# A change to a kernel

A Trainium2 kernel in raw Bass. Each change is traced through the code before it is run; then its result is given, and at the end why.

## The inputs

From the reference program:

~~~python
kernel_name = 'mk_prb_d4_jaxref_r8_e42a52'
~~~

The reference program's inputs, by name, type and shape:

~~~text
L0_attn_x: float32 [4, 512, 256]
L0_attn_A: float32 [256, 64]
L0_attn_B: float32 [256, 64]
L0_attn_C_w: float32 [256, 256]
L0_attn_C_b: float32 [256]
L0_attn_D_w: float32 [256, 256]
L0_attn_D_b: float32 [256]
L0_attn_log_delta: float32 [256]
L0_ffn_in_gamma: float32 [256]
L0_ffn_in_beta: float32 [256]
L0_ffn_agg_w: float32 [256, 256]
L0_ffn_agg_b: float32 [256]
L0_ffn_pn_gamma: float32 [256]
L0_ffn_pn_beta: float32 [256]
L0_ffn_d1_w: float32 [256, 1024]
L0_ffn_d1_b: float32 [1024]
L0_ffn_d2_w: float32 [1024, 256]
L0_ffn_d2_b: float32 [256]
L0_ffn_bc_w: float32 [256, 256]
L0_ffn_bc_b: float32 [256]
L0_ffn_gate_w: float32 [256, 256]
L0_ffn_gate_b: float32 [256]
L0_ffn_out_gamma: float32 [256]
L0_ffn_out_beta: float32 [256]
L1_ffn_gate_w: float32 [32, 256]
L1_ffn_gate_b: float32 [32]
L1_ffn_w_gate: float32 [32, 256, 128]
L1_ffn_b_gate: float32 [32, 128]
L1_ffn_w_up: float32 [32, 256, 128]
L1_ffn_b_up: float32 [32, 128]
L1_ffn_w_down: float32 [32, 128, 256]
L1_ffn_b_down: float32 [32, 256]
L2_attn_Wq: float32 [256, 1024]
L2_attn_Wk: float32 [256, 1024]
L2_attn_Wv: float32 [256, 2048]
L2_attn_Wg: float32 [256, 2048]
L2_attn_Ws: float32 [256, 1024]
L2_attn_Wo: float32 [2048, 256]
L2_attn_g_norm_weight: float32 [128]
L2_ffn_ln1_w: float32 [256]
L2_ffn_ln2_w: float32 [256]
L2_ffn_kv_d_w: float32 [256, 64]
L2_ffn_q_d_w: float32 [256, 64]
L2_ffn_k_u_w: float32 [64, 128]
L2_ffn_v_u_w: float32 [64, 256]
L2_ffn_q_u_w: float32 [64, 128]
L2_ffn_rope_k_w: float32 [256, 128]
L2_ffn_rope_q_w: float32 [64, 128]
L2_ffn_o_w: float32 [256, 256]
L2_ffn_sh_gate: float32 [256, 128]
L2_ffn_sh_up: float32 [256, 128]
L2_ffn_sh_down: float32 [128, 256]
L2_ffn_r_gate: float32 [7, 256, 128]
L2_ffn_r_up: float32 [7, 256, 128]
L2_ffn_r_down: float32 [7, 128, 256]
L2_ffn_router_w: float32 [256, 7]
L2_ffn_router_b: float32 [7]
L3_attn_qkv: float32 [256, 768]
L3_attn_o_proj: float32 [256, 256]
L3_attn_gamma: float32 [256]
L3_attn_beta: float32 [256]
L3_ffn_gate_w: float32 [256, 8]
L3_ffn_w0: float32 [8, 256, 512]
L3_ffn_w1: float32 [8, 256, 512]
L3_ffn_wo: float32 [8, 512, 256]
L3_ffn_decoder_segment_ids: int32 [4, 256]
L3_ffn_decoder_positions: int32 [4, 256]
~~~

## The kernel

This version passes the check below. Parts that the changes do not touch are left out, as marked.

~~~python
from contextlib import ExitStack
import numpy as np
import concourse.bass as bass
from concourse import mybir
F32 = mybir.dt.float32
ALU = mybir.AluOpType
ACT = mybir.ActivationFunctionType
AX = mybir.AxisListType
P = 128
ROW = 260
B, T, D = 4, 512, 256
TOK = B * T
# ... lines 13 to 18 stand in the diff
C_KEYS = C_COUNT + 32
C_SPARE = C_KEYS + 2
# ... lines 21 to 27 left out
class Steps:
    def __init__(self, eng, sem, base=0, total=None):
        self.eng, self.sem, self.base, self.total, self.n = eng, sem, base, total, 0
    def __call__(self, instruction):
        instruction.then_inc(self.sem, 1)
        self.n += 1
        self.eng.wait_ge(self.sem, self.base + self.n)
    def close(self):
        assert self.total is None or self.n == self.total, self.n
# ... lines 37 to 39 left out
class Stage:
    def __init__(self, nc, keep, scope, name):
        self.nc, self.keep, self.scope, self.name = nc, keep, scope, name
    def sem(self, name):
        handle = self.nc.alloc_semaphore(name=f"{self.name}_{name}")
        self.keep.append(handle)
        return handle
    def sb(self, name, shape):
        return self.scope.enter_context(self.nc.sbuf_tensor(f"{self.name}_{name}", shape, F32))
# ... lines 49 to 52 left out
    def ps(self, name, shape):
        return self.scope.enter_context(self.nc.psum_tensor(f"{self.name}_{name}", shape, F32))
class Split:
    def __init__(self, hi, lo):
        self.hi, self.lo = hi, lo
# ... lines 58 to 61 left out
        ins = pe.matmul(out, a, b, start=start and k == 0, stop=stop and k == 2, **kw)
# ... lines 63 to 77 left out
def col_group(t, g, p):
    return t[:].rearrange("d c (g q p) -> d c g q p", q=P, p=2)[:, :, g, :, p]
def setup(nc, st, core, dram, zeros, out_T, also_load):
    sem = st.sem
# ... lines 82 to 115 left out
    do(eng.scalar_tensor_tensor(out=var[:], in0=raw[:, :, 2], scalar=4.0 / D, in1=var[:],
                                op0=ALU.mult, op1=ALU.add))
    do(eng.scalar_tensor_tensor(out=var[:], in0=raw[:, :, 5], scalar=4.0 / D, in1=var[:],
                                op0=ALU.mult, op1=ALU.add))
# ... lines 120 to 124 left out
class Normalise:
    BANKS = 4
    BY_DVE = 0
    def __init__(self, st, core, src, tok_out, out_T, eps, rms=False, gain=None, shift=None, also_load=None, ring=4,
                 turned=None, parts=2, row=None, banks=None):
        self.core, self.src, self.tok_out, self.out_T, self.eps, self.rms = core, src, tok_out, out_T, eps, rms
        self.gain, self.shift, self.also_load, self.ring, self.parts = gain, shift, also_load, ring, parts
        self.PER = TILES // parts
        self.raw = st.sb("raw", [P, TILES, 6])
# ... lines 134 to 139 left out
            self.turned = st.ps("turned", [P, self.BANKS, 512]) if turned is None else turned
            banks = [self.turned[:, k, :] for k in range(self.BANKS)]
        self.banks = banks
# ... lines 143 to 145 left out
        self.rows_ready, self.rows_turned, self.rows_taken = (
            st.sem("rows_ready"), st.sem("rows_turned"), st.sem("rows_taken"))
        self.taken_by_dve = st.sem("taken_by_dve")
        self.n_gain = (gain is not None) + (shift is not None)
        self.do = None
    def row_of(self, t):
        return self.tok_out[:, t, :] if self.tok_out is not None else self.row[t % self.ring]
    def bank(self, t):
        return self.banks[t % len(self.banks)]
    def of(self, part):
        return range(part * self.PER, (part + 1) * self.PER)
    def sync(self, sp):
        for k, w in enumerate((self.gain, self.shift)):
            if w is not None:
                sp.dma_start(self.gs[:, k, :], in_chunks(w), allow_slow_non_contiguous=True).then_inc(self.gain_in, 16)
        if self.also_load is not None:
            self.also_load(sp)
    def part_stats(self, dve, part):
        raw, tiles = self.raw, slice(part * self.PER, (part + 1) * self.PER)
        if self.do is None:
            self.do = Steps(dve, self.dve_step)
        do = self.do
# ... lines 168 to 179 left out
        do(dve.scalar_tensor_tensor(out=x, in0=raw[:, tiles, 2], scalar=4.0 / D, in1=x, op0=ALU.mult, op1=ALU.add))
        do(dve.scalar_tensor_tensor(out=x, in0=raw[:, tiles, 5], scalar=4.0 / D, in1=x, op0=ALU.mult, op1=ALU.add))
# ... lines 182 to 198 left out
    def part_rows(self, dve, part):
        for t in self.of(part):
            self.tile_row(dve, t)
    def vector(self, dve):
        for part in range(self.parts):
            self.part_stats(dve, part)
        for part in range(self.parts):
            self.part_rows(dve, part)
    def part_power(self, pool, part):
        tiles = slice(part * self.PER, (part + 1) * self.PER)
        pool.wait_ge(self.var_ready, part + 1)
        pool.tensor_tensor(self.rstd[:, tiles], self.var[:, tiles], self.core.consts[:, C_HALF:C_HALF + self.PER],
                           ALU.pow).then_inc(self.rstd_ready, 1)
    def gpsimd(self, pool):
        for part in range(self.parts):
            self.part_power(pool, part)
    def tile_turn(self, pe, t):
        pe.wait_ge(self.rows_ready, t + 1)
        before, by_act = t - len(self.banks), TILES - self.BY_DVE
        if before >= by_act:
            pe.wait_ge(self.taken_by_dve, before - by_act + 1)
        elif before >= 0:
            pe.wait_ge(self.rows_taken, before + 1)
        for c in range(DC):
            ins = pe.transpose(self.bank(t)[:, c * P:(c + 1) * P], self.row_of(t)[:, c * P:(c + 1) * P], self.core.ident)
        ins.then_inc(self.rows_turned, 1)
    def tensor(self, pe, behind=None):
        for t in range(TILES):
            self.tile_turn(pe, t)
            if behind is not None and t >= 2:
                pe.wait_ge(self.rows_taken, t - 1)
                behind(t - 2)
        if behind is not None:
            for t in range(TILES - 2, TILES):
                pe.wait_ge(self.rows_taken, t + 1)
                behind(t)
    def tile_out(self, act, t):
        act.wait_ge(self.rows_turned, t + 1)
        out, turned = col_group(self.out_T, t // 2, t % 2), self.bank(t)[:, 0:D]
# ... lines 238 to 246 left out
        ins.then_inc(self.rows_taken, 1)
# ... lines 248 to 256 left out
    def last_tiles_out(self, dve):
        dve.wait_ge(self.gain_in, 16 * self.n_gain)
        for t in range(TILES - self.BY_DVE, TILES):
            dve.wait_ge(self.rows_turned, t + 1)
            out = col_group(self.out_T, t // 2, t % 2)
            for c in range(DC):
                ins = dve.tensor_scalar(out[:, c, :], self.bank(t)[:, c * P:(c + 1) * P], self.gs[:, 0, c:c + 1],
# ... lines 264 to 302 stand in the diff
        block.vector(n.vector)
        block.gpsimd(n.gpsimd)
        block.tensor(n.tensor)
        block.scalar(n.scalar)
class MixWeights:
    HIDDEN = 1024
    def __init__(self, st, dram):
        self.dram, HC = dram, self.HIDDEN // P
        self.c, self.d, self.g, self.agg, self.bc = (st.sb(n, [P, DC, D]) for n in ("w_c", "w_d", "w_g", "w_agg", "w_bc"))
        self.up, self.down = st.sb("w1", [P, DC, self.HIDDEN]), st.sb("w2", [P, HC, D])
        self.cols, self.b1, self.rows = st.sb("cols", [P, 5, DC]), st.sb("b1", [B, self.HIDDEN]), st.sb("rows", [B, 6, D])
        self.ab, self.out_norm = st.sb("ab", [P, 2, DC, 64]), st.sb("out_norm", [P, 2, D])
        self.proj_in, self.small_in, self.agg_in, self.mlp_in, self.out_in = (st.sem(n) for n in (
            "proj_w_in", "small_in", "agg_w_in", "mlp_w_in", "out_norm_in"))
        self.SMALL = 16 * 14
    def load(self, sp):
        dram = self.dram
# ... lines 320 to 335 left out
def layer0_mix(nc, st, core, w, gsT, gateT, last_rows, also_store):
    sem = st.sem
    HC = w.HIDDEN // P
    KS = 4
    cols, rows, ab = w.cols, w.rows, w.ab
# ... lines 341 to 344 left out
    raw, mean, var, rstd = st.sb("traw", [B, 6]), st.sb("tmean", [B, 1]), st.sb("tvar", [B, 1]), st.sb("trstd", [B, 1])
# ... lines 346 to 348 left out
    turned, hidden_turned, to_all, out_rows = pS[:, 0:DC * B], pS[:, 8:8 + HC * B], pS[:, 48:48 + DC * B], pS[0:B, 256:512]
# ... lines 350 to 557 left out
    sem = st.sem
# ... lines 559 to 562 left out
    raw = st.sb("raw", [P, TILES, 6])
# ... lines 564 to 630 left out
            def add(t):
                dve.wait_ge(s["gained"], t + 1)
                dve.wait_ge(s["rstd_ready"], t // HALF + 1)
                dve.wait_ge(s["x_added"], t + 1)
                dve.scalar_tensor_tensor(out=core.x[:, t, :], in0=y[:, t, :], scalar=rstd[:, t:t + 1],
                                         in1=core.x[:, t, :], op0=ALU.mult, op1=ALU.add).then_inc(s["added"], 1)
# ... lines 637 to 642 left out
class Attention1:
    HD, H2, PAD = 16, 8, 32
    def __init__(self, st, core, slots, bank4):
        HD, H2, PAD = self.HD, self.H2, self.PAD
        self.core, self.slots = core, slots
        self.keys, self.e = st.sb("keys", [P, 2, DC, P]), st.sb("e", [P, 2, H2, P])
        self.vals, self.sums = st.sb("vals", [P, 2, H2, PAD]), st.sb("sums", [P, 2, DC, P])
        self.inv, self.part = st.sb("inv", [P, 2, H2]), st.sb("part", [P, 2, H2, HD])
        self.ps = bank4[:].rearrange("q j (p c k) -> q j p c k", p=2, c=DC)
        self.po = st.ps("out", [P, 2, 2, DC, P])
        (self.ones, self.keys_ready, self.vals_ready, self.scores_ready, self.exp_ready, self.masked, self.summed,
         self.sums_copied, self.out_ready, self.inv_ready, self.scaled, self.tile_done) = (st.sem(n) for n in (
             "ones keys_ready vals_ready scores_ready exp_ready masked summed sums_copied out_ready inv_ready scaled "
             "tile_done").split())
    def own(self, t, p):
        return t.rearrange("q (h two d) -> q h two d", two=2, d=self.HD)[:, :, p, :]
    def sync(self, sp):
        self.slots.load_rest(sp)
    def gpsimd(self, pool):
        pool.memset(self.vals[:], 1.0).then_inc(self.ones, 1)
    SENT = 8
# ... lines 664 to 668 left out
        def scores(g, p, first=False):
# ... lines 670 to 693 left out
        scores(0, 0, first=True)
# ... lines 695 to 707 left out
        core, HD = self.core, self.HD
# ... lines 709 to 744 left out
        core, HD, H2 = self.core, self.HD, self.H2
# ... lines 746 to 772 left out
class AbcWeights:
    WQ, WV = 3 * DC * P, 3 * DC * P + 2 * DC * 2 * P
    WC = WV + 2 * D
    def __init__(self, st, dram, raw):
        self.dram, self.PV = dram, 2 * P
        self.raw, self.parts = raw, st.sb_parts("w", [P, 2, self.WC])
        self.arrived, self.hi_ready, self.split = [st.sem("w0_in"), st.sem("w1_in")], st.sem("w_hi"), st.sem("w_split")
# ... lines 780 to 785 left out
    def load(self, sp, slot, hp):
        for k, n in enumerate(("Ws", "Wq", "Wk")):
            sp.dma_start(self.qks(self.raw, slot)[:, k, :, :],
                         in_chunks(self.dram["L2_attn_" + n])[:, :, bass.ds(hp * P, P)]
                         ).then_inc(self.arrived[slot], 16)
        for k, n in enumerate(("Wv", "Wg")):
            sp.dma_start(self.vg(self.raw, slot)[:, k, :, :],
                         in_chunks(self.dram["L2_attn_" + n])[:, :, bass.ds(hp * self.PV, self.PV)]
                         ).then_inc(self.arrived[slot], 16)
        sp.dma_start(self.out(self.raw, slot), in_chunks(self.dram["L2_attn_Wo"])[:, bass.ds(hp * 2, 2), :]
                     ).then_inc(self.arrived[slot], 16)
# ... lines 797 to 803 stand in the diff
    PER = 2 * B
    ROUNDS = HP // 2
    ones = core.consts[:, C_ONE:C_ONE + 1].to_broadcast([P, T])
    w_raw, w_in_parts, w_out, w_qks, w_vg, load = w.raw, w.parts, w.out, w.qks, w.vg, w.load
# ... lines 808 to 811 left out
    v, gate = (st.sb(n, [P, 2, NCH, PV]) for n in ("v", "gate"))
    sm, am = st.sb("sm", [P, 2, NCH, P]), st.sb("am", [P, 2, NCH, P])
# ... lines 814 to 819 left out
    on = st.sb("on", [P, 2, NCH, DV])
# ... lines 821 to 825 left out
    pc = st.ps("pc", [P, T])
# ... lines 827 to 839 left out
    BEFORE = {"s": ("gate_ready", 2, 0, 0), "k": ("k_tok_ready", 1, 0, 0), "q": ("hv_step", 3, 0, 0),
              "v0": ("s_clipped", 1, 1, 1), "v1": ("k_copied", 1, 1, 1), "g0": ("q_copied", 1, 1, 1),
              "g1": ("v_copied", 2, 1, 1), "kt": ("v_copied", 2, 2, 1), "et": ("gate_ready", 2, 1, 1)}
    per_unit = {"v_copied": 2, "gate_ready": 2, "hv_step": 3, "v_ready": 2, "g_ready": 2, "tanh_ready": 2, "r_ready": 2}
    def bank(name):
# ... lines 845 to 850 stand in the diff
    heads8 = lambda a: a.rearrange("t c (h m) -> t (c h) m", h=2)
    def gated_by(k):
        return gate[:, k % 2].rearrange("t c (h v) -> t c h v", h=2)
# ... lines 854 to 857 left out
    def rounds(eng, unit):
        for u in range(ROUNDS * PER):
            unit(u, u % PER, u == 0, u == ROUNDS * PER - 1)
    with nc.Block() as block:
        @block.sync
# ... lines 863 to 868 stand in the diff
                    load(sp, slot, i * 2 + slot)
            rn.sync(sp)
# ... lines 871 to 873 left out
        def _(pool):
            def rest_of_weights(slot, n):
                pool.wait_ge(w_hi, n)
                pool.tensor_tensor(w_in_parts.lo[:, slot, :], w_raw[:, slot, :],
                                   w_in_parts.hi[:, slot, :].bitcast(F32), ALU.subtract).then_inc(w_split, B)
            def unit(u, k, first, last):
# ... lines 880 to 889 left out
                pool.wait_ge(s["gate_ready"], 2 * (u + 1))
# ... lines 891 to 896 stand in the diff
        def _(pe):
            def ring_free(name, u):
                by, per, step, own = BEFORE[name]
                if own or u:
                    pe.wait_ge(s[by], per * u + step)
# ... lines 902 to 924 left out
            def turn(fill, src, need, done, u):
# ... lines 926 to 929 left out
                ins.then_inc(s[done], 1)
            def scores(u, k):
# ... lines 932 to 935 left out
                for c in range(NCH):
                    for h in range(2):
                        rows, cols = slice(DK * h, DK * h + DK), slice(c * P, (c + 1) * P)
                        ins = pe.matmul(pst[:, h, c, :], kT[rows, k % 2, cols], qT[rows, k % 2, cols],
                                        start=True, stop=True)
                ins.then_inc(s["scores_ready"], 1)
# ... lines 942 to 947 stand in the diff
                    for h in range(2):
                        m = slice(DK * h, DK * h + DK)
                        ins = pe.matmul(pc[m, c * DK:(c + 1) * DK], k_tok[:, k % 2, c, m], e_tok[:, k % 2, c, m],
# ... lines 951 to 1032 left out
            def unit(u, k, first, last):
# ... lines 1034 to 1046 left out
                if not first:
                    emit(u - 1, (k - 1) % PER)
                project("g0")
# ... lines 1050 to 1056 stand in the diff
            pe.wait_ge(s["gate_ready"], 2 * HP * B)
            for t in rn.of(0):
                rn.tile_turn(pe, t)
# ... lines 1060 to 1064 left out
        def _(act):
            act.preload_act_table(ACT.Exp)
            act.wait_ge(s["once_in"], 16)
            def split_weights(slot, loads):
                act.wait_ge(w_in[slot], loads)
                act.activation(w_in_parts.hi[:, slot, :], w_raw[:, slot, :], ACT.Copy).then_inc(w_hi, B)
            def copy(ready, n, out, in_, done, **kw):
                act.wait_ge(s[ready], n)
                act.activation(out, in_, ACT.Copy, **kw).then_inc(s[done], 1)
# ... lines 1074 to 1089 left out
            def emit(u):
                act.wait_ge(s["o_turned"], u + 1)
                act.activation(oT.hi[:], pde[:], ACT.Copy, scale=gnorm[:, 0:1]).then_inc(s["oT_ready"], 1)
            def unit(u, k, first, last):
                n, kn = u + 1, (k + 1) % PER
                if not last:
                    project_e(n, kn)
                    project_q(n, kn)
                if not first:
                    emit(u - 1)
                if not last:
                    project_v(n, kn, 0)
                act.wait_ge(s["logit_step"], 2 * (u + 1))
                act.activation(ex[:], lg[:], ACT.Exp).then_inc(s["ex_ready"], 1)
                if not last:
                    project_v(n, kn, 1)
# ... lines 1106 to 1112 stand in the diff
                        i = h * NCH + c
                        act.activation(sq[:, h, c, :], pov[:, h, c, :], ACT.Square, accum_out=ms[:, i:i + 1]
# ... lines 1115 to 1132 left out
        def _(dve):
# ... lines 1134 to 1188 left out
            def split_out(u):
                dve.wait_ge(s["oT_ready"], u + 1)
                dve.scalar_tensor_tensor(out=oT.lo[:], in0=pde[:], scalar=gnorm[:, 0:1], in1=oT.hi[:].bitcast(F32),
                                         op0=ALU.mult, op1=ALU.subtract).then_inc(s["oT_split"], 1)
            def emit(u, k):
                dve.wait_ge(s["y_ready"], u + 1)
                b = k % B
                x = core.x[:, 4 * b:4 * b + 4, :]
# ... lines 1197 to 1202 stand in the diff
                if not last:
                    project_s(n, kn)
                if not first:
# ... lines 1206 to 1213 left out
                dve.tensor_tensor(lgT[:], pc[:], rT[:, k % 2], ALU.mult).then_inc(s["lgT_ready"], 1)
# ... lines 1215 to 1228 left out
                do.close()
                dve.tensor_tensor(heads8(wt[:]), heads8(ex[:]), den[:].unsqueeze(2).to_broadcast([P, 8, DK]),
# ... lines 1231 to 1242 stand in the diff
                    rn.part_rows(dve, 0)
                mean_square(u)
            project_s(0, 0)
            project_k(0, 0)
            project_c(0, 0)
            project_r(0, 0, 0)
# ... lines 1249 to 1254 stand in the diff
            split_out(HP * B - 1)
            rn.part_rows(dve, 1)
            emit(HP * B - 1, PER - 1)
class Attention2Weights:
    def __init__(self, st, dram, row):
        LAT = 64
        at = 0
# ... lines 1262 to 1277 left out
    def load(self, sp):
        for dst, src in self.loads:
            sp.dma_start(dst, src).then_inc(self.loaded, 16)
def layer2_attention(nc, st, core, dram, aT, w, also_load):
    sem = st.sem
    H, LAT, HD = 16, 64, 16
    G = 4 * B
    VW = HD + 1
# ... lines 1286 to 1322 left out
        for pair in range(2):
# ... lines 1324 to 1637 left out
    s.gate, s.up, s.down = dram["L1_ffn_w_gate"], dram["L1_ffn_w_up"], dram["L1_ffn_w_down"]
# ... lines 1639 to 1646 left out
    s.gate, s.up, s.down, s.down_b = dram["L2_gate"], dram["L2_up"], dram["L2_down"], None
# ... lines 1648 to 1653 left out
    s.gate, s.up, s.down, s.down_b = dram["L3_ffn_w0"], dram["L3_ffn_w1"], dram["L3_ffn_wo"], None
# ... lines 1655 to 1658 left out
    def __init__(self, st, spec):
        self.spec = spec
        self.w, self.bias = st.sb("router_w", [P, DC, 32]), st.sb("router_b", [P, spec.routed])
        self.loaded, self.padded = st.sem("router_in"), st.sem("router_padded")
    def load(self, sp):
        sp.dma_start(self.w[:, :, 0:self.spec.routed], in_chunks(self.spec.router)).then_inc(self.loaded, 16)
        sp.dma_start(self.bias[:], on_all_partitions(self.spec.router_bias, P)).then_inc(self.loaded, 16)
    def gpsimd(self, pool):
        pool.memset(self.w[:, :, self.spec.routed:32], 0.0).then_inc(self.padded, 1)
def experts(nc, st, core, spec, aT, router, also_load):
    sem = st.sem
    E = spec.experts
    I = spec.gate.shape[2]
# ... lines 1672 to 1676 left out
    PER = BLOCKS * MC
# ... lines 1678 to 1682 left out
    PIECES = WC // PIECE
# ... lines 1684 to 1688 left out
    raw, hidden = st.sb("raw", [P, 2, 512]), st.sb_parts("hidden", [P, RING, 512])
# ... lines 1690 to 1692 left out
        gate, up = st.sb("gate", [P, 2, 512]), st.sb("up", [P, 2, 512])
# ... lines 1694 to 1701 left out
    def load(sp, u, e):
        for view, src, pattern in ((gate_w, spec.gate, "e (c p) i -> p (e c) i"),
                                   (up_w, spec.up, "e (c p) i -> p (e c) i"),
                                   (down_w, spec.down, "e (m p) d -> p (e m) d")):
            sp.dma_start(view(w_raw, u), src[bass.ds(e, 1)].rearrange(pattern, p=P)).then_inc(w_in[u], 16)
# ... lines 1707 to 1719 left out
        for half in range(2):
# ... lines 1721 to 1728 left out
    py = st.ps("py", [P, 2, 4, D])
    g_ready, u_ready, g_taken, u_taken = (sem(n) for n in ("g_ready", "u_ready", "g_taken", "u_taken"))
    silu_ready, up_clipped = sem("silu_ready"), sem("up_clipped")
    raw_ready, hi_ready, hidden_ready = sem("raw_ready"), sem("hi_ready"), sem("hidden_ready")
    y_ready, y_taken = sem("y_ready"), sem("y_taken")
    R, K = spec.routed, spec.top
# ... lines 1735 to 1737 left out
    weight, hit, total = st.sb("weight", [P, TILES, K]), st.sb("hit", [P, TILES, R]), st.sb("total", [P, TILES])
    a_hi, lo_by_dve, lo_by_pool, step, picked, sigmoid_done = (sem(n) for n in (
        "a_hi", "lo_by_dve", "lo_by_pool", "step", "picked", "sigmoid_done"))
    turned_ready, turned_copied, products = sem("turned_ready"), sem("turned_copied"), sem("products")
    HALF = TILES // 2
    turned, turned_sb = ([t[:, h, 0:2 * P] for h in range(2)] for t in (pu, raw))
# ... lines 1744 to 1752 left out
        do = Steps(dve, step)
# ... lines 1754 to 1786 left out
        first = LAG if U == 2 else 0
        step = 3 if PIECES > 1 else 1
# ... lines 1789 to 1797 left out
    with nc.Block() as block:
# ... lines 1799 to 1928 left out
        def _(dve):
# ... lines 1930 to 1973 left out
            def body(i, first, last):
                for k in range(STEPS + (LAG + 1 if last else 0)):
# ... lines 1976 to 1981 left out
                    done = k - LAG - 1
                    if done % MC == MC - 1 and not (first and done < 0):
                        weigh(i, done // MC)
# ... lines 1985 to 1991 stand in the diff
        rows = self.blocks * P
        self.xs = nc.dram_tensor(layer + "_slots_in", [rows, ROW], F32).ap()
        self.ys = nc.dram_tensor(layer + "_pairs_out", [PAIR_ROWS + self.K * TOK, D], F32).ap()
        self.cleared, self.scattered, self.loaded = st.sem("cleared"), st.sem("scattered"), st.sem("loaded")
        self.router_in, self.ROUTER = st.sem("router_in"), 16 * (1 + (spec.router_bias is not None))
    def clear(self, sp, zeros):
        for rows, zero in self.clearings(zeros):
# ... lines 1999 to 2005 stand in the diff
        self.owner = st.sb("owner", [P, self.blocks])
# ... lines 2007 to 2013 left out
    def scatter(self, pool, core, first, end):
        for n in range(first, end):
            k, t = n // TILES, n % TILES
            pool.indirect_dma_start(self.xs[:, :], bass.IndirectOffsetOnAxis(ap=self.row_of[:, k, t:t + 1], axis=0),
                                    core.rows[:, t, :], None).then_inc(self.scattered, 16)
# ... lines 2019 to 2026 left out
        do(dve.scalar_tensor_tensor(out=spare[:], in0=marks[:, :, 0], scalar=0.0,
                                    in1=core.consts[:, C_SLOT + blocks.start:C_SLOT + blocks.stop],
                                    op0=ALU.is_equal, op1=ALU.mult))
        do(dve.tensor_tensor(self.to_row[:, blocks], turn[:], spare[:], ALU.add))
    def pair_rows(self, t):
        return self.ys[PAIR_ROWS:PAIR_ROWS + self.K * TOK, :].rearrange("(k t q) d -> t q k d", k=self.K, t=TILES)[t]
class Slots1(Slots):
# ... lines 2034 to 2039 left out
    def place(self, st):
        E, I = self.E, self.I
# ... lines 2042 to 2053 left out
    def load_first(self, sp):
        self.load_router(sp)
        self.load_half(sp, 0)
# ... lines 2057 to 2060 left out
        spec = self.spec
# ... lines 2062 to 2077 left out
        self.gate, self.up = (st.sb(n, [P, self.E, DC * self.I]) for n in ("gate_w", "up_w"))
        self.down = st.sb("down_w", [P, self.E, self.MC * D])
        self.LOADED = 16 * (2 * DC + self.MC)
    def load(self, sp):
        self.load_router(sp)
        for to, src, chunks in ((self.gate, self.spec.gate, DC), (self.up, self.spec.up, DC),
                                (self.down, self.spec.down, self.MC)):
            for c in range(chunks):
                sp.dma_start(to[:].rearrange("p e (c n) -> p e c n", c=chunks)[:, :, c, :],
                             src[:, c * P:(c + 1) * P, :].rearrange("e p n -> p e n")).then_inc(self.loaded, 16)
def slots_route(nc, st, core, r, aT, norm, beside=None, weights=None, send=None, then=None):
    sem = st.sem
# ... lines 2090 to 2130 left out
    with nc.Block() as block:
# ... lines 2132 to 2226 left out
        def _(dve):
# ... lines 2228 to 2296 left out
            dve.wait_ge(s["act_done"], 1 + (r.cw is not None))
# ... lines 2298 to 2300 left out
            if r.cw is not None:
# ... lines 2302 to 2305 left out
                do(dve.tensor_tensor(member, member, total[:].unsqueeze(2).to_broadcast([P, TILES, E]), ALU.mult))
                do(dve.tensor_tensor(r.cw[:], r.cw[:], member, ALU.mult))
# ... lines 2308 to 2315 stand in the diff
                if k:
                    dve.wait_ge(added, 2 * r.K * g + 2 * (k - 1) + t % 2 + 1)
                dve.scalar_tensor_tensor(out=core.x[:, t, :], in0=landed[:, t, k, :], scalar=r.weight[:, t, k:k + 1],
                                         in1=core.x[:, t, :], op0=ALU.mult, op1=ALU.add).then_inc(added, 1)
def slots_experts(nc, st, core, r):
    sem = st.sem
    spec, E, K, I, NB = r.spec, r.E, r.K, r.I, r.blocks
# ... lines 2323 to 2349 left out
    back_in = [sem(f"back_in{g}") for g in range(GROUPS)]
    with nc.Block() as block:
        @block.sync
        def _(sp):
            sp.wait_ge(r.scattered, 16 * r.PAIRS)
            for c in range(CHUNKS):
# ... lines 2356 to 2359 left out
                for k in range(n):
                    some = CH // n
                    sp.dma_start(xb[:, c % XR, k * some:(k + 1) * some],
                                 r.xs[(c * CH + k * some) * P:(c * CH + (k + 1) * some) * P, :].rearrange(
# ... lines 2364 to 2370 stand in the diff
            pe.wait_ge(r.loaded, r.LOADED)
            def turn_x(i):
# ... lines 2373 to 2486 left out
        def _(dve):
# ... lines 2488 to 2526 left out
            for i in range(NP + 1):
# ... lines 2528 to 2531 left out
                if i < NP:
# ... lines 2533 to 2539 stand in the diff
    RING = 4
# ... lines 2541 to 2545 left out
    landed = r.gate[:].rearrange("p (t e) (k d) -> p t (e k) d", t=TILES // 2, d=D).rearrange(
# ... lines 2547 to 2552 left out
    back_in, out_stored = [sem(f"back_in{g}") for g in range(GROUPS)], sem("out_stored")
# ... lines 2554 to 2687 left out
    def __init__(self, st, dram):
        self.dram = dram
        self.qkvT, self.o = st.sb("qkvT", [P, 3 * DC, D]), st.sb("o_w", [P, DC, D])
        self.qk, self.vo = self.qkvT[:, 0:DC], self.o[:]
        self.loaded, self.ready, self.copied = st.sem("loaded"), st.sem("w_ready"), st.sem("w_copied")
    def load(self, sp):
        sp.dma_start(self.qkvT[:], in_chunks(self.dram["L3_qkvT"])).then_inc(self.loaded, 16)
        sp.dma_start(self.o[:], in_chunks(self.dram["L3_attn_o_proj"])).then_inc(self.loaded, 16)
    def tensor(self, pe, banks):
        pe.wait_ge(self.loaded, 32)
        for bank, left, right in ((banks[0], self.qkvT[:, 0:DC], self.qkvT[:, DC:2 * DC]),
                                  (banks[1], self.qkvT[:, 2 * DC:3 * DC], self.o)):
            for c in range(DC):
                for k in range(DC):
                    ins = pe.matmul(bank[:, c * D:(c + 1) * D], left[:, k, c * P:(c + 1) * P], right[:, k, :],
                                    start=(k == 0), stop=(k == DC - 1))
            ins.then_inc(self.ready, 1)
# ... lines 2705 to 2710 left out
def layer3_attention(nc, st, core, weights, aT, slots, sent):
# ... lines 2712 to 2725 left out
    with nc.Block() as block:
# ... lines 2727 to 2828 left out
        def _(dve):
# ... lines 2830 to 2852 left out
            for b in range(B):
# ... lines 2854 to 2859 left out
                dve.wait_ge(s["turned"], 3 * b + 3)
# ... lines 2861 to 2870 left out
def build(nc, dram, out):
    with ExitStack() as keep:
        core, used, lasting = Core(), [], []
        def resident(name, shape):
            return keep.enter_context(nc.sbuf_tensor(name, shape, F32))
# ... lines 2876 to 2881 stand in the diff
        core.neg = core.consts[:, C_NEG:C_NEG + P]
        core.blk = core.consts[:, C_BLK:C_BLK + P]
        def run(name, f, *args, **kw):
            with ExitStack() as scope:
                f(nc, Stage(nc, used, scope, name), core, *args, **kw)
        def channel_major(scope, layer):
            return scope.enter_context(nc.sbuf_tensor(f"{layer}_xnT", [P, DC, TOK], F32))
        if 0 in LAYERS:
            with ExitStack() as scope:
# ... lines 2891 to 2896 stand in the diff
                run("s", setup, dram, zeros, core.xnT, w0.load)
                gsT, gateT, last_rows = st.sb("gsT", [P, DC, TOK]), st.sb("gateT", [P, DC, TOK]), st.sb("last", [B, D])
                run("m0", layer0_mix, w0, gsT, gateT, last_rows, lambda sp: (r1.clear(sp, zeros), r3.clear(sp, zeros)))
                run("j0", layer0_join, w0, gsT, gateT)
        if 1 in LAYERS:
            with ExitStack() as scope:
                r1.place(Stage(nc, used, scope, "f1"))
                with ExitStack() as inner:
                    core.xnT = channel_major(inner, "l1")
                    norm1 = Normalise(Stage(nc, used, inner, "n1"), core, core.x, core.xn, core.xnT, 1e-5,
                                      also_load=r1.load_first)
# ... lines 2908 to 2910 left out
        if 2 in LAYERS:
            release(nc, used)
            with ExitStack() as scope:
                st = Stage(nc, used, scope, "l2")
                aT = st.sb("aT", [P, DC, TOK])
                router2 = Router2(st, layer2_spec(dram))
                with ExitStack() as inner:
                    raw = Stage(nc, used, inner, "a2").sb("w_raw", [P, 2, AbcWeights.WC])
                    w2 = Attention2Weights(Stage(nc, used, inner, "b2"), dram, raw[:].rearrange("p s n -> p (s n)"))
# ... lines 2920 to 2927 stand in the diff
                release(nc, used)
                r3.place(Stage(nc, used, scope, "f3"))
                with ExitStack() as inner:
                    with ExitStack() as routing:
                        xnT = channel_major(routing, "l3")
                        norm3 = Normalise(Stage(nc, used, routing, "n3"), core, core.x, core.xn, xnT, 1e-5,
                                          also_load=r3.load)
# ... lines 2935 to 2938 left out
                        SENT = TILES // 4
# ... lines 2940 to 2999 left out
def kernel(**inputs):
# ... lines 3001 to 3004 left out
    dram = {n: nc.dram_tensor(n + "_dram", a.shape, mybir.dt.from_np(a.dtype), kind="ExternalInput").ap()
# ... lines 3006 to 3010 left out
~~~

## The check

Each version is built for the chip and then run in the instruction-level simulator with its race detector on. The run must end, and the outputs must be finite and agree with the reference within bounds. A version can fail by a data race, a semaphore race, a deadlock, NaN or inf, wrong values, a read of memory that it has not written, or a refusal by the build. The simulator fills memory that was never written with NaN and refuses most reads of bytes that still belong to an earlier tile.

## Change 1, to the kernel above

~~~diff
--- before.py
+++ after.py
@@ -13,6 +13,7 @@
 TILES = TOK // P
 DC = D // P
 GROUPS = TILES // 2
+SOON = TILES // 2
 TB = T // P
 NEG = -1e30
 C_ID, C_TRI, C_NEG, C_BLK, C_EVEN, C_HALF, C_ONE, C_COUNT = 0, 128, 256, 384, 512, 514, 530, 531
@@ -264,39 +265,73 @@
                                         self.gs[:, 1, c:c + 1], ALU.mult, ALU.add)
             ins.then_inc(self.taken_by_dve, 1)
 class NormaliseSplit(Normalise):
-    BEHIND, AT = 3, 8
-    def __init__(self, st, core, src, tok_out, dst, eps, w):
-        Normalise.__init__(self, st, core, src, tok_out, None, eps, also_load=w.load_first)
-        self.dst, self.w, self.hi_out = dst, w, st.sem("hi_out")
+    BEHIND = 3
+    def __init__(self, st, core, src, tok_out, dst, eps, w, late):
+        Normalise.__init__(self, st, core, src, tok_out, None, eps, parts=B, banks=[None] * self.BANKS)
+        self.dst, self.w, self.late, self.hi_out = dst, w, late, st.sem("hi_out")
+    def sync(self, sp):
+        self.w.load_first(sp)
+        self.late.load(sp, 0)
+    def gpsimd(self, pool):
+        for part in range(SOON // self.PER):
+            self.part_power(pool, part)
+    def tensor(self, pe):
+        for t in range(SOON):
+            self.tile_turn(pe, t)
+    def tile_rest(self, dve, t):
+        lo, hi = (col_group(x, t // 2, t % 2) for x in (self.dst.lo, self.dst.hi))
+        dve.tensor_tensor(lo, self.bank(t)[:, 0:D].rearrange("p (c q) -> p c q", c=DC), hi.bitcast(F32),
+                          ALU.subtract).then_inc(self.rows_taken, 1)
+    def tile_hi(self, act, t):
+        act.wait_ge(self.rows_turned, t + 1)
+        act.activation(col_group(self.dst.hi, t // 2, t % 2),
+                       self.bank(t)[:, 0:D].rearrange("p (c q) -> p c q", c=DC), ACT.Copy).then_inc(self.hi_out, 1)
     def vector(self, dve):
-        for part in range(self.parts):
+        for part in range(SOON // self.PER):
             self.part_stats(dve, part)
-        for t in range(TILES + self.BEHIND):
-            if t < TILES:
+        for t in range(SOON + self.BEHIND):
+            if t < SOON:
                 self.tile_row(dve, t)
             if t >= self.BEHIND:
-                n = t - self.BEHIND
-                dve.wait_ge(self.hi_out, n + 1)
-                lo, hi = (col_group(x, n // 2, n % 2) for x in (self.dst.lo, self.dst.hi))
-                dve.tensor_tensor(lo, self.bank(n)[:, 0:D].rearrange("p (c q) -> p c q", c=DC), hi.bitcast(F32),
-                                  ALU.subtract).then_inc(self.rows_taken, 1)
+                dve.wait_ge(self.hi_out, t - self.BEHIND + 1)
+                self.tile_rest(dve, t - self.BEHIND)
         w = self.w
         dve.wait_ge(w.hi_ready, B)
         dve.tensor_tensor(w.parts.lo[:, 0, :], w.raw[:, 0, :], w.parts.hi[:, 0, :].bitcast(F32), ALU.subtract
                           ).then_inc(w.split, B)
     def scalar(self, act):
         w = self.w
-        for t in range(TILES):
-            if t == self.AT:
-                act.wait_ge(w.arrived[0], 96)
-                act.activation(w.parts.hi[:, 0, :], w.raw[:, 0, :], ACT.Copy).then_inc(w.hi_ready, B)
-            act.wait_ge(self.rows_turned, t + 1)
-            act.activation(col_group(self.dst.hi, t // 2, t % 2),
-                           self.bank(t)[:, 0:D].rearrange("p (c q) -> p c q", c=DC), ACT.Copy).then_inc(self.hi_out, 1)
+        for t in range(SOON):
+            self.tile_hi(act, t)
+        act.wait_ge(w.arrived[0], 96)
+        act.activation(w.parts.hi[:, 0, :], w.raw[:, 0, :], ACT.Copy).then_inc(w.hi_ready, B)
+    def use_bank(self, bank):
+        self.banks = [bank[:, k * D:(k + 1) * D] for k in range(2)]
+    def late_pair(self, batch, half):
+        first = batch * self.PER + 2 * half
+        return range(first, first + 2)
+    def late_turn(self, pe, batch, half):
+        for t in self.late_pair(batch, half):
+            pe.wait_ge(self.rows_ready, t + 1)
+            pe.wait_ge(self.rows_taken, t - t % 2)
+            for c in range(DC):
+                ins = pe.transpose(self.bank(t)[:, c * P:(c + 1) * P], self.row_of(t)[:, c * P:(c + 1) * P],
+                                   self.core.ident)
+            ins.then_inc(self.rows_turned, 1)
+    def late_hi(self, act, batch, half):
+        for t in self.late_pair(batch, half):
+            self.tile_hi(act, t)
+    def late_rest(self, dve, batch, half):
+        pair = self.late_pair(batch, half)
+        dve.wait_ge(self.hi_out, pair.stop)
+        for t in pair:
+            self.tile_rest(dve, t)
 def normalise(nc, st, core, *args, **kw):
     in_stage(nc, Normalise(st, core, *args, **kw))
-def normalise_split(nc, st, core, *args):
-    in_stage(nc, NormaliseSplit(st, core, *args))
+def normalise_split(nc, st, core, n):
+    turned = st.ps("turned", [P, n.BANKS, 512])
+    n.banks = [turned[:, k, :] for k in range(n.BANKS)]
+    in_stage(nc, n)
 def in_stage(nc, n):
     with nc.Block() as block:
         block.sync(n.sync)
@@ -797,7 +832,7 @@
     def load_first(self, sp):
         for slot in range(2):
             self.load(sp, slot, slot)
-def layer2_abc(nc, st, core, dram, a, w, aT, w2):
+def layer2_abc(nc, st, core, dram, a, w, aT, w2, norm):
     sem = st.sem
     HP, DK, DV, NCH = 8, 64, 128, TB
     PV = 2 * DV
@@ -845,6 +880,10 @@
         return ring[BANK[name]]
     def chunks(a):
         return a.rearrange("t (c m) -> t c m", c=NCH)
+    norm.use_bank(pc[:])
+    late = norm.late
+    def late_batch(u):
+        return u + 2 if u + 2 < B else None
     pst = pab[:].rearrange("j h (c t) -> j h c t", c=NCH)
     pov = pde[:].rearrange("t h (c v) -> t h c v", c=NCH)
     pyy = pab[:].rearrange("t b (c v) -> t (b c) v", v=PV)
@@ -863,6 +902,8 @@
         def _(sp):
             sp.dma_start(gnorm[:], dram["L2_attn_g_norm_weight"].unsqueeze(1),
                          allow_slow_non_contiguous=True).then_inc(s["once_in"], 16)
+            sp.wait_ge(late.added, late.LOT * late.r.K)
+            late.load(sp, 1)
             for i in range(1, ROUNDS):
                 for slot in range(2):
                     sp.wait_ge(s["y_ready"], (i - 1) * PER + (slot + 1) * B)
@@ -891,6 +932,10 @@
                 pool.tensor_tensor(gated_by(k), gated_by(k),
                                    rstd[:].rearrange("t (h c) -> t c h", h=2).unsqueeze(3).to_broadcast(
                                        [P, NCH, 2, DV]), ALU.mult).then_inc(s["gr_ready"], 1)
+            late.add(pool, 0)
+            norm.part_power(pool, 2)
+            late.add(pool, 1)
+            norm.part_power(pool, 3)
             rounds(pool, unit)
             rn.part_power(pool, 1)
         @block.tensor
@@ -942,6 +987,8 @@
             def chunk_sums(u, k):
                 pe.wait_ge(s["k_tok_ready"], u + 1)
                 pe.wait_ge(s["e_tok_ready"], u + 1)
+                if u and late_batch(u - 1) is not None:
+                    pe.wait_ge(norm.rows_taken, (late_batch(u - 1) + 1) * norm.PER)
                 if not (isinstance(u, int) and u == 0):
                     pe.wait_ge(s["wT_ready"], u)
                 for c in range(3):
@@ -1050,7 +1097,12 @@
                 turn_w(u)
                 project("g1")
                 weights(u, k)
+                batch = late_batch(u)
+                if batch is not None:
+                    norm.late_turn(pe, batch, 0)
                 project("kt et")
+                if batch is not None:
+                    norm.late_turn(pe, batch, 1)
                 ov(u, k)
             part("s q k v0 v1 g0 g1 kt et", 0, 0)
             rounds(pe, unit)
@@ -1106,7 +1158,13 @@
                     project_g(n, kn, 0)
                 if not last:
                     project_g(n, kn, 1)
+                batch = late_batch(u)
+                if batch is not None:
+                    norm.late_hi(act, batch, 0)
+                if not last:
                     project_turned(n, kn, ("kt", "et"))
+                if batch is not None:
+                    norm.late_hi(act, batch, 1)
                 act.wait_ge(s["ov_ready"], u + 1)
                 for h in range(2):
                     for c in range(NCH):
@@ -1197,6 +1255,7 @@
                 dve.tensor_tensor(x, pyy, x, ALU.add).then_inc(s["y_added"], 1)
             def unit(u, k, first, last):
                 n, kn = u + 1, (k + 1) % PER
+                batch = late_batch(u)
                 mask("scores_ready", sm, "sm_ready", u)
                 prefix_v(u)
                 prefix_k(u)
@@ -1231,12 +1290,20 @@
                                   ALU.mult).then_inc(s["wt_ready"], 1)
                 if not first:
                     emit(u - 1, (k - 1) % PER)
+                if batch is not None:
+                    if u:
+                        dve.wait_ge(late.added, (batch - 1) * late.LOT * late.r.K)
+                        norm.part_stats(dve, batch)
+                    norm.part_rows(dve, batch)
                 dve.wait_ge(s["w_turned"], u + 1)
                 dve.tensor_tensor(wT[:], pc[:], rT[:, k % 2], ALU.mult).then_inc(s["wT_ready"], 1)
                 if not last:
                     project_g(n, kn, 0)
                     project_r(n, kn, 1)
                 mask("am_sums", am, "am_ready", u)
+                if batch is not None:
+                    norm.late_rest(dve, batch, 0)
+                    norm.late_rest(dve, batch, 1)
                 if not last:
                     project_g(n, kn, 1)
                 if last:
@@ -1249,6 +1316,8 @@
             project_r(0, 0, 1)
             project_g(0, 0, 0)
             project_g(0, 0, 1)
+            dve.wait_ge(late.added, late.LOT * late.r.K)
+            norm.part_stats(dve, 2)
             rounds(dve, unit)
             rn.part_stats(dve, 1)
             gated(HP * B - 1)
@@ -1985,7 +2054,7 @@
             rounds(dve, body)
 class Slots:
     def __init__(self, nc, st, layer, spec):
-        self.spec = spec
+        self.spec, self.kept_weight = spec, None
         self.E, self.K, self.I = spec.routed, spec.top, spec.gate.shape[2]
         self.blocks = self.K * TILES + self.E - self.FEWER
         self.PAIRS = self.K * TILES
@@ -1999,7 +2068,7 @@
             sp.dma_start(rows, zero).then_inc(self.cleared, 16)
     def place_pairs(self, st):
         u32 = mybir.dt.uint32
-        self.weight = st.sb("weight", [P, TILES, self.K])
+        self.weight = self.kept_weight if self.kept_weight is not None else st.sb("weight", [P, TILES, self.K])
         self.cw = st.sb("cw", [P, TILES, self.E]) if self.spec.down_b is not None else None
         self.row_of = st.scope.enter_context(st.nc.sbuf_tensor(st.name + "_row_of", [P, self.K, TILES], u32))
         self.owner_of = st.scope.enter_context(st.nc.sbuf_tensor(st.name + "_owner_of", [P, self.blocks], u32))
@@ -2308,8 +2377,8 @@
             if then is not None:
                 dve.sem_inc(s["scratch_free"], 1)
                 then.vector(dve)
-def add_pairs(dve, core, r, landed, back_in, added):
-    for g in range(GROUPS):
+def add_pairs(dve, core, r, landed, back_in, added, groups=GROUPS):
+    for g in range(groups):
         dve.wait_ge(back_in[g], 32)
         for k in range(r.K):
             for t in (2 * g, 2 * g + 1):
@@ -2364,7 +2433,7 @@
                                      "(b q) d -> q b d", q=P)).then_inc(first_in[k] if c == 0 else x_in[c % XR], 16)
             for k in range(YR):
                 sp.wait_ge(stored[k], 32 * (NP // YR))
-            for t in range(TILES):
+            for t in range(SOON):
                 sp.dma_start(landed[:, t], r.pair_rows(t)).then_inc(back_in[t // 2], 16)
         @block.tensor
         def _(pe):
@@ -2533,7 +2602,27 @@
                     clip(i)
                     if 2 * i % CH == 0:
                         find_rows(2 * i // CH)
-            add_pairs(dve, core, r, landed, back_in, s["added"])
+            add_pairs(dve, core, r, landed, back_in, s["added"], SOON // 2)
+class LatePairs:
+    LOT = TB
+    def __init__(self, st, core, r, room):
+        self.core, self.r = core, r
+        self.landed = room.rearrange("p c n -> p (c n)").rearrange("p (t k d) -> p t k d", t=self.LOT, k=r.K)
+        self.arrived, self.added = [st.sem(f"late_in{n}") for n in range(2)], st.sem("late_added")
+    def load(self, sp, n):
+        for t in range(self.LOT):
+            sp.dma_start(self.landed[:, t], self.r.pair_rows(SOON + n * self.LOT + t)).then_inc(self.arrived[n], 16)
+    def add(self, pool, n):
+        pool.wait_ge(self.arrived[n], 16 * self.LOT)
+        done = n * self.LOT * self.r.K
+        for k in range(self.r.K):
+            for t in range(self.LOT):
+                at = SOON + n * self.LOT + t
+                if k:
+                    pool.wait_ge(self.added, done + (k - 1) * self.LOT + t + 1)
+                pool.scalar_tensor_tensor(out=self.core.x[:, at, :], in0=self.landed[:, t, k, :],
+                                          scalar=self.r.weight[:, at, k:k + 1], in1=self.core.x[:, at, :],
+                                          op0=ALU.mult, op1=ALU.add).then_inc(self.added, 1)
 def slots_experts3(nc, st, core, r, out):
     sem = st.sem
     E, K, I, MC, NB = r.E, r.K, r.I, r.MC, r.blocks
@@ -2876,6 +2965,7 @@
         core.x, core.rows = resident("x", [P, TILES, D]), resident("xn", [P, TILES, ROW])
         core.xn, core.marks = core.rows[:, :, 0:D], core.rows[:, :, D:ROW]
         core.consts = resident("consts", [P, C_END])
+        pair_weight = resident("pair_weight", [P, TILES, 4])
         core.ab_sum, core.bcT = resident("ab_sum", [P, DC]), resident("bcT", [P, DC, B])
         core.ident = core.consts[:, C_ID:C_ID + P]
         core.tri = core.consts[:, C_TRI:C_TRI + P]
@@ -2891,6 +2981,7 @@
                 st = Stage(nc, used, scope, "l0")
                 zeros = st.sb("zeros", [P, 2 * ROW])
                 r1 = Slots1(nc, st, "l1", layer1_spec(dram))
+                r1.kept_weight = pair_weight[:]
                 r3 = Slots3(nc, Stage(nc, lasting, scope, "f3"), "l3", layer3_spec(dram))
                 w0 = MixWeights(Stage(nc, used, scope, "m0"), dram)
                 core.xnT = channel_major(scope, "l0")
@@ -2920,8 +3011,10 @@
                     with ExitStack() as linear:
                         a = Stage(nc, used, linear, "l2").sb_parts("xnT", [P, DC, TOK])
                         w = AbcWeights(Stage(nc, used, linear, "a2"), dram, raw)
-                        run("n2", normalise_split, core.x, core.xn, a, 1e-5, w)
-                        run("a2", layer2_abc, dram, a, w, aT, w2)
+                        late = LatePairs(Stage(nc, used, linear, "n2"), core, r1, aT[:])
+                        n2 = NormaliseSplit(Stage(nc, used, linear, "n2"), core, core.x, core.xn, a, 1e-5, w, late)
+                        run("n2", normalise_split, n2)
+                        run("a2", layer2_abc, dram, a, w, aT, w2, n2)
                     run("b2", layer2_attention, dram, aT, w2, router2.load)
                 w3 = Attention3Weights(Stage(nc, lasting, scope, "w3"), dram)
                 run("f2", experts, layer2_spec(dram), aT, router2, w3.load)
~~~

### Trace

1. The diff, hunk by hunk.
 - `SOON = TILES // 2` = 8, with TILES 16, TB 4, B 4, DC 2.
 - `NormaliseSplit`: four parts of four tiles. `vector`, `tensor`, `scalar` and `gpsimd` handle tiles 0..7 only. `late_turn`, `late_hi` and `late_rest` handle tiles 8..15, and `use_bank` gives them two halves of one bank.
 - `normalise_split` takes a ready object and sets its four PSUM banks.
 - `layer2_abc`: `norm.use_bank(pc[:])`, and `late_batch(u)` gives 2, 3 for u = 0, 1, else None.
 - SP: waits `late.added`, then loads lot 1.
 - Pool: `late.add` and `part_power(2)`, `part_power(3)` before `rounds`.
 - PE: an extra `rows_taken` wait in `chunk_sums`, and two `late_turn` calls.
 - ACT: two `late_hi` calls, and the `last` test is split.
 - DVE: `part_stats(2)` before `rounds`; `part_stats(3)`, `part_rows` and `late_rest` inside units.
 - `Slots`: `kept_weight`, backed by the resident `pair_weight` [P,16,4].
 - `add_pairs` gets `groups`; `slots_experts` loads and adds only tiles 0..7.
 - `LatePairs`: loads into `aT`, adds on Pool, semaphores `late_in0`, `late_in1`, `late_added`.
 - `build`: the new objects are created and passed.

2. Shapes and space. `aT` is [P, 2, 2048], 4096 floats. `landed` splits it as t=4, k=K, d. With K = 4, which the width of `pair_weight` implies, d = 256 = D. A lot is 4 DMAs, 64 increments, and `pool.wait_ge(self.arrived[n], 16 * self.LOT)` is 64. `pair_weight` costs 256 bytes per partition and replaces a buffer of the same size in layer 1's scope. Growth is small.

3. Is `r1.weight` still alive in layer 2? `r1.kept_weight = pair_weight[:]` is set before `r1.place`, and `place_pairs` takes it. It is allocated in `keep`, so routing writes the bytes that `late.add` reads. Each operand of the Pool `scalar_tensor_tensor` is in SBUF, so the ban on PSUM is not touched; the Trainium skill does not say whether GpSimd carries that instruction.

4. Reuse of `landed`. Lot 0 is loaded in block n2 on SP, after the earlier block's `stored` waits. `late.add(pool, 0)` makes 4 × 4 = 16 increments of `late.added`. SP waits `late.LOT * late.r.K` = 16 and then loads lot 1, so lot 0 has been read. Within a lot, k = 1, t = 0 waits for `done + 0 + 0 + 1`, the first add of tile 0. k = 3, t = 3 waits for done + 12. This closes. `rn` writes `aT` only after `rn` rows, which DVE makes after its wait for 32 adds.

5. Late counts. `rows_taken` is 8 after block n2. Batch 2 covers tiles 8..11. `late_turn(pe, 2, 0)` waits `rows_ready` 9 and 10 and `rows_taken` 8. The second half waits `rows_taken` 10, which the first `late_rest` gives. In unit 1, `chunk_sums` waits `rows_taken >= (2 + 1) * 4` = 12; in unit 2, 16. These numbers agree.

6. The shared bank. `use_bank` puts tiles 8 and 9 into the halves of `pc`, 512 floats, one bank. PE increments `rows_turned` after tile 8 and goes on to transpose tile 9. ACT's `tile_hi` waits only `rows_turned >= t + 1` = 9, then reads half 0. Does anything keep that read from PE's write of half 1? DVE waits `hi_out` for the whole pair and PE's next pair waits `rows_taken`, but no printed line holds ACT until tile 9 is turned. The Trainium skill's PSUM page says two engines on one bank and quadrant collide even at disjoint columns. This is a possible conflict in unit 0, if the detector works per bank.

7. Is PE → DVE → Pool free of a cycle? Pool's program in block a2 begins with:
 `late.add(pool, 0)`, `norm.part_power(pool, 2)`, `late.add(pool, 1)`, `norm.part_power(pool, 3)`, `rounds(pool, unit)`.
 All four precede Pool's unit 0. `part_power(3)` begins with `pool.wait_ge(self.var_ready, part + 1)`, that is `var_ready >= 4`. Pool's stream therefore stops there until DVE has done `part_stats` for the fourth part.

8. Where is that fourth part made? Parts 0 and 1 are in block n2 (`SOON // self.PER` = 2). Part 2 is before DVE's `rounds`, after `late.added >= 16`. Part 3 is in DVE's unit 1: `if u:` holds at u = 1, batch = 3, wait for 32 adds, `norm.part_stats(dve, 3)`. The 32 adds themselves do arrive, because `late.add(pool, 1)` stands before the blocked wait and needs only SP's lot 1. `part_power(2)` is also served.

9. What precedes `part_stats(3)` in DVE's unit 1? The line just above is
 `emit(u - 1, (k - 1) % PER)`, that is `emit(0, 0)`, which begins with `dve.wait_ge(s["y_ready"], u + 1)`: y of unit 0 must be finished. So the question is whether y of unit 0 needs Pool's unit 0.

10. Follow y of unit 0 back. The output projection uses `oT`, whose hi half ACT makes after `o_turned`, and whose lo half DVE makes in `split_out`. The turned rows come from DVE's `gated`: the tail shows the order `gated(HP * B - 1)`, `split_out(HP * B - 1)`, `emit(HP * B - 1, PER - 1)`. The gate is scaled on Pool, in unit u:
 `pool.tensor_tensor(gated_by(k), gated_by(k), rstd[:]..., ALU.mult).then_inc(s["gr_ready"], 1)`.
 This is the multiplication by the reciprocal norm, and it stands inside Pool's `unit`. The body of `gated` and its wait for `gr_ready` are left out, but the product has no use except in the gated output, and a `gr_ready` semaphore is raised for a consumer.

11. The cycle, with values. Pool waits `var_ready >= 4` with 3 present. DVE gives the fourth only after `emit(0, 0)`, which needs `y_ready >= 1`. That needs `oT` of unit 0, which needs `gated(0)` and so `gr_ready >= 1`. Pool raises that only in unit 0, behind its wait. Pool has one in-order stream, and no other engine calls `part_power`. Neither side can move.

12. Could DVE pass unit 1 early? Unit 0 is `first`, so it skips `emit`, and with u = 0 it skips `part_stats`; it uses part 2, already served. Unit 0 also runs `late_rest` for tiles 8..11, which PE and ACT can supply. Unit 1 then meets the wait. The stop is independent of timing.

13. Remaining places. `norm.do` is a `Steps` object made in block n2 and used again in a2; its count continues on one semaphore, and no release stands between the two `run` calls. `core.x` tiles 8..15 are written by Pool before DVE's later emits of batches 2 and 3, ordered by the waits for 16 and 32.

14. Weighing. Two faults stand. The conflict on `pc` in unit 0 is met earlier in time but needs the detector to treat disjoint halves of a bank as one. The cycle of step 11 holds on every schedule: Pool's `part_power(3)` waits for statistics that DVE computes only after the result of Pool's own unit 0. The forecast is a hang in unit 1, with the bank conflict as the alternative.

Verdict before the run: it deadlocks (chance of passing: 5 in 100).

### Result

The version was refused by the build.

~~~text
ValueError: I-9112: Engine Pool is invalid for TensorScalarPtr instruction. Must be DVE. A scalar_tensor_tensor runs only on the Vector engine (DVE), and the compiler refuses the program. Use nc.vector.scalar_tensor_tensor
  line 2976, in run: f(nc, Stage(nc, used, scope, name), core, *args, **kw)
  line 914, in layer2_abc: @block.gpsimd
  line 935, in _: late.add(pool, 0)
  line 2623, in add: pool.scalar_tensor_tensor(out=self.core.x[:, at, :], in0=self.landed[:, t, k, :],
~~~

## Trying a fix

I-9112 says that Pool cannot run a TensorScalarPtr instruction. Lines 935 and 2623 lead from `late.add(pool, 0)` to `pool.scalar_tensor_tensor`, which the change wrote in `LatePairs.add`. The old adds ran on DVE. The repair needs an operation Pool has: `tensor_tensor` with a broadcast weight, then adds, with a wait between. This leaves the adds on Pool.

Step 11's cycle likely lies behind the refusal. Pool waits for `var_ready` 4 before unit 0, while DVE makes it after `emit(0, 0)`. Statistics before `rounds` need only 32 adds, so that place avoids relying on left-out unit lines. Step 6's bank overlap also remains: ACT may read tile 8's half while PE writes tile 9's. ACT must wait for the pair, as `late_rest` does.

~~~diff
--- before.py
+++ after.py
@@ -320,4 +320,5 @@
             ins.then_inc(self.rows_turned, 1)
     def late_hi(self, act, batch, half):
+        act.wait_ge(self.rows_turned, self.late_pair(batch, half).stop)
         for t in self.late_pair(batch, half):
             self.tile_hi(act, t)
@@ -1292,7 +1293,4 @@
                     emit(u - 1, (k - 1) % PER)
                 if batch is not None:
-                    if u:
-                        dve.wait_ge(late.added, (batch - 1) * late.LOT * late.r.K)
-                        norm.part_stats(dve, batch)
                     norm.part_rows(dve, batch)
                 dve.wait_ge(s["w_turned"], u + 1)
@@ -1319,4 +1317,6 @@
             dve.wait_ge(late.added, late.LOT * late.r.K)
             norm.part_stats(dve, 2)
+            dve.wait_ge(late.added, 2 * late.LOT * late.r.K)
+            norm.part_stats(dve, 3)
             rounds(dve, unit)
             rn.part_stats(dve, 1)
@@ -2610,4 +2610,5 @@
         self.landed = room.rearrange("p c n -> p (c n)").rearrange("p (t k d) -> p t k d", t=self.LOT, k=r.K)
         self.arrived, self.added = [st.sem(f"late_in{n}") for n in range(2)], st.sem("late_added")
+        self.weighed = st.sem("late_weighed")
     def load(self, sp, n):
         for t in range(self.LOT):
@@ -2616,4 +2617,9 @@
         pool.wait_ge(self.arrived[n], 16 * self.LOT)
         done = n * self.LOT * self.r.K
+        start = SOON + n * self.LOT
+        pool.tensor_tensor(self.landed, self.landed,
+                           self.r.weight[:, start:start + self.LOT, :].unsqueeze(3).to_broadcast(
+                               [P, self.LOT, self.r.K, D]), ALU.mult).then_inc(self.weighed, 1)
+        pool.wait_ge(self.weighed, n + 1)
         for k in range(self.r.K):
             for t in range(self.LOT):
@@ -2621,7 +2627,6 @@
                 if k:
                     pool.wait_ge(self.added, done + (k - 1) * self.LOT + t + 1)
-                pool.scalar_tensor_tensor(out=self.core.x[:, at, :], in0=self.landed[:, t, k, :],
-                                          scalar=self.r.weight[:, at, k:k + 1], in1=self.core.x[:, at, :],
-                                          op0=ALU.mult, op1=ALU.add).then_inc(self.added, 1)
+                pool.tensor_tensor(self.core.x[:, at, :], self.landed[:, t, k, :], self.core.x[:, at, :],
+                                   ALU.add).then_inc(self.added, 1)
 def slots_experts3(nc, st, core, r, out):
     sem = st.sem
~~~

Pool now issues only `tensor_tensor`, a form it already uses with a four-dimensional broadcast. The product is waited for before the adds, and the adds still make 16 increments per lot, so SP's reload stays ordered. Pool's prelude and DVE's prelude now need no unit. The added risks are one semaphore more and the layout of the broadcast. Left-out lines, such as the waits in `weights` and the `Steps` object carried across blocks, could still hide a fault. Chance of passing: 70 in 100.

The patched version passed the check.

The run confirms that the build takes the patched `LatePairs.add` and that the check passes; the patched version was not run on a chip. The patch cures the refusal. The cycle rests on the left-out `gated`, and no run tested its hunk or the bank wait alone. DVE now waits for all 32 adds before unit 0, giving up their overlap with it. "Pool now issues only `tensor_tensor`" holds for `LatePairs.add`; elsewhere Pool issues `pool.memset`.

## Why change 1 failed

The deciding rule comes from the message: a `scalar_tensor_tensor` runs on the Vector engine alone. Shapes, semaphore counts and schedule play no part in the refusal. Before the change the adds of all 16 tiles stood in `add_pairs`, which is called with `dve`, so the rule was kept without any line that tests it.

On a chip. The build refuses this version, so no program exists and nothing reaches a chip.

The trace in hindsight. Step 3 had the line in hand. It tested only that the operands are in SBUF and moved on without settling whether Pool can run the instruction. The printed code pointed the other way: the fused calls in `part_stats`, `split_out` and `add_pairs` are on DVE, while Pool's printed elementwise arithmetic is `tensor_tensor`. Step 14 then ranked only schedule faults, although a build refusal precedes any schedule.

The cycle of steps 7 to 12 was never run, and `gated`, on which it rests, is left out. The patched version does not have it, because the statistics of part 3 no longer follow `emit(0, 0)`. The step 6 conflict on `pc` was not run either; the patched version closes it with a wait for the whole pair in `late_hi`. The pass does not show whether either would have failed.

To carry over. When a change moves a `scalar_tensor_tensor` from DVE to Pool, check first that the build accepts that instruction on Pool; operands in SBUF do not settle it, and here only DVE is allowed.
